# A change to a kernel

A Trainium2 kernel in raw Bass. Each change is traced through the code before it is run; then its result is given, and at the end why.

## The inputs

From the reference program:

~~~python
kernel_name = 'mk_decoder_preln_d1_seqx_r4_d2cd27'
~~~

The reference program's inputs, by name, type and shape:

~~~text
x: float32 [16, 256, 256]
ctx_2048: float32 [16, 256, 512]
mask_BxS2_fk1: float32 [16, 256]
L0_attn_w_qkv: float32 [1024, 256]
L0_attn_w_gated: float32 [512, 256]
L0_attn_w_proj: float32 [256, 512]
L0_attn_decay: float32 [8]
L0_xattn_W_src: float32 [512, 512]
L0_xattn_b_src: float32 [512]
L0_xattn_W_tgt: float32 [256, 256]
L0_xattn_b_tgt: float32 [256]
L0_xattn_W_out: float32 [256, 512]
L0_xattn_b_out: float32 [256]
L0_ffn_rw1: float32 [256, 256]
L0_ffn_rb1: float32 [256]
L0_ffn_rw2: float32 [256, 8]
L0_ffn_rb2: float32 [8]
L0_ffn_ew1: float32 [8, 256, 512]
L0_ffn_eb1: float32 [8, 512]
L0_ffn_ew2: float32 [8, 512, 256]
L0_ffn_eb2: float32 [8, 256]
~~~

## The kernel

This version passes the check below. Parts that the changes do not touch are left out, as marked.

~~~python
import concourse.bass as bass
from concourse import mybir
from contextlib import ExitStack
B, T, D, CTX = 16, 256, 256, 512
P = 128
NT = B * T // P
TPB = T // P
KD, KC = D // P, CTX // P
NH = 8
DV = 512 // NH
DH = D // NH
HPG = P // DH
KV = 512 // P
E, H = 8, 512
KH = H // P
SC = T + P
# ... lines 17 to 23 stand in the diff
X_ITEMS = (["act", "dve", "act", "dve"] + ["act"] * 5 + ["act", "dve"] * 2 + ["act"] * 4 + ["act", "dve"] * 2
           + ["act", "act", "dve", "dve", "dve"])
(X_V, X_Y, X_T2, X_Q, X_S, X_P, X_RS, X_U, X_RB, X_O, X_NK) = (
# ... lines 27 to 29 left out
R_BANKS, X_BANKS, Z_BANKS = 3, 4, 1
TOPK = 2
# ... lines 32 to 37 stand in the diff
SCALE = DH ** -0.5
def previous(items, n, ring):
# ... lines 40 to 44 left out
def build(nc, x, ctxT, maskrow, maskcol, wqkT, wvT, wgT, wpT, decay, wsT, bsk, bsv, wtT, bt, woT, bo,
# ... lines 46 to 54 left out
    with ctx:
        def sb(name, shape, dt=f32, stack=None):
            return (stack or ctx).enter_context(nc.sbuf_tensor(name, shape, dt))
        def sem(name):
            return ctx.enter_context(nc.semaphore(name))
        psum = ctx.enter_context(nc.psum_tensor("psum", [P, 8, BANK], f32))
        run = sb("run", [P, E])
        base = sb("base", [P, E])
        pad = sb("pad", [P, ROW])
        iota_t = sb("iota_t", [P, FT])
        parity = sb("parity", [P, FT])
# ... lines 66 to 76 left out
        t_pad = sb("t_pad", [P, FT])
        tab_f = sb("tab_f", [P, FT])
        before_t = sb("before_t", [P, FT])
# ... lines 80 to 86 stand in the diff
        ident = sb("ident", [P, P])
# ... lines 88 to 96 stand in the diff
        rot_a = s1("rot_a", [P, TPB, 2 * D])
        rot_b = s1("rot_b", [P, TPB, 2 * D])
        vc = s1("vc", [P, TPB, 512])
        gate = s1("gate", [P, KV, T])
# ... lines 101 to 142 stand in the diff
        ones1 = s1("ones1", [2, P])
        ones1b = s1("ones1b", [P, P], bf16)
        iota8 = s1("iota8", [P, E])
        xc = s1("xc", [P, TPB, D])
        before = s1("before", [P, P], bf16)
        onesb = s1("onesb", [P, P], bf16)
        xn3 = s1("xn3", [P, TPB, ROW])
        ids = s1("ids", [P, NT])
# ... lines 151 to 155 left out
        mhalf = s1("mhalf", [P, TPB * NH])
        before_f = R[:, 5, 0:P]
# ... lines 158 to 163 stand in the diff
        rsum = s1("rsum", [P, TPB, NH])
        rinv = s1("rinv", [P, TPB, NH])
# ... lines 166 to 175 left out
        wt = s1("wt", [P, TPB, TOPK])
# ... lines 177 to 183 left out
        two = ctx
# ... lines 185 to 190 stand in the diff
        hT = s2("hT", [P, 2, 2, KH * P], f32r)
        yo = s2("yo", [P, 4, D])
        w_part = s2("w_part", [P, 2, TOPK])
# ... lines 194 to 200 stand in the diff
        r_by_dve = sem("r_by_dve")
# ... lines 202 to 209 left out
        wvc_done = sem("wvc_done")
        setup = sem("setup")
        ones_s = sem("ones_s")
        setup2 = sem("setup2")
        neg_done = sem("neg_done")
        rotab = sem("rotab")
        rot = sem("rot")
# ... lines 217 to 222 stand in the diff
        r1_s = sem("r1_s")
# ... lines 224 to 229 left out
        phase1 = sem("phase1")
# ... lines 231 to 263 left out
        picked = sem("picked")
# ... lines 265 to 271 stand in the diff
        mrow_in = sem("mrow_in")
# ... lines 273 to 308 left out
        def hold(eng):
            eng.sem_inc(held, 1)
        def rbank(n):
            return psum[:, n % R_BANKS, :]
        def xbank(n):
            return psum[:, R_BANKS + n % X_BANKS, :]
# ... lines 315 to 320 stand in the diff
            xv = x.rearrange("(n p) d -> p n d", p=P)
            outv = out.rearrange("(n p) d -> p n d", p=P)
            def load(name, dst, src):
                sp.dma_start(dst, src).then_inc(ld[name], 16)
# ... lines 325 to 347 stand in the diff
            def store_x2(b):
                sp.wait_ge(xc_s, b + 1)
                sp.dma_start(outv[:, tiles(b), :], xc[:]).then_inc(x2_out, 16)
# ... lines 351 to 363 stand in the diff
                context(b)
                sp.wait_ge(xa_used, b + 1)
                load_x(b + 1)
                store_x2(b - 1)
            sp.wait_ge(x_filled, x_item(B - 2, X_V[1]))
# ... lines 369 to 371 left out
            def weights(e):
                for n, src in enumerate((ew1, ew2)):
                    sp.dma_start(w12[:, e, n, 1, :].bitcast(f32), src[:, e, :]).then_inc(w_in[e], 16)
            sp.wait_ge(*r_read(B - 1, R_RB + 1))
            for e in range(EARLY):
                weights(e)
            sp.wait_ge(*x_read(B - 1, X_O))
# ... lines 379 to 385 stand in the diff
                at = sp.value_load(run_i[0:1, e:e + 1], min_val=e * CAP, max_val=e * CAP + B * T)
                sp.dma_start(slot_in[bass.ds(at, P), :], pad[:]).then_inc(padded, 16)
            sp.dma_start(slot_in[E * CAP:ROWS, :], pad[:]).then_inc(padded, 16)
            sp.wait_ge(tab_s, 4)
            sp.wait_ge(padded, 16 * (E + 1))
# ... lines 391 to 401 left out
            with sp.Fori(2, FT // 2) as h:
                for slot in range(2):
# ... lines 404 to 406 left out
                    sp.wait_ge(picked, i - 1)
                    hold(sp)
                    load_tile(i, slot)
        @block.tensor
# ... lines 411 to 416 stand in the diff
                        last = nc.tensor.transpose(bank[:, c * T + t * P:c * T + (t + 1) * P],
                                                   src[:, t, c * P:(c + 1) * P], ident[:])
                return last
            def filled(ring, ins):
                ins.then_inc({"r": r_filled, "x": x_filled, "z": z_filled}[ring], 1)
            def r_xt(b):
                pe.wait_ge(xn_s[0], b * TPB + TPB)
                pe.wait_ge(*r_free(b, R_XT))
                filled("r", transpose_rows(rbank(R_XT), xn, KD))
            def r_qk(b):
# ... lines 427 to 448 stand in the diff
                pe.wait_ge(rot, TPB * (b + 1))
                for n in range(2):
                    pe.wait_ge(*r_free(b, R_QT + n))
                    filled("r", transpose_rows(rbank(R_QT + n), rot_a[:, :, n * D:(n + 1) * D], KD))
            def r_scores(b, h):
                if h == 0:
                    pe.wait_ge(*r_read(b, R_KT))
                pe.wait_ge(*r_free(b, R_S[h]))
                g, r = h // HPG, DH * (h % HPG)
                o = rbank(R_S[h])
                mm(o[:, 0:T], kT[r:r + DH, g, 0:P], qT[r:r + DH, g, :], True, True)
                filled("r", mm(o[:, T:SC], kT[r:r + DH, g, P:T], qT[r:r + DH, g, P:T], True, True))
            def r_out(b):
# ... lines 462 to 472 left out
            def r_var(b):
                pe.wait_ge(sq_done, 2 * (b + 1))
                pe.wait_ge(*r_free(b, R_VAR))
                for t in range(TPB):
                    for g in range(KV):
                        last = mm(rbank(R_VAR)[:, t * NH:(t + 1) * NH], sq[:, g, t * P:(t + 1) * P], sel64[:, g, :],
# ... lines 479 to 488 stand in the diff
                for n in range(2):
                    pe.wait_ge(*r_free(b, R_RB + n))
                    for j in range(2):
                        last = mm(rbank(R_RB + n)[:, j * T:(j + 1) * T], sel8[:, 2 * n + j, :], gr[:], True, True)
                    filled("r", last)
# ... lines 494 to 501 left out
            def x_t2(b):
                pe.wait_ge(xn_s[1], TPB * (b + 1))
# ... lines 504 to 522 stand in the diff
                for g in range(KD):
# ... lines 524 to 540 left out
            def x_probs(b, t, r):
# ... lines 542 to 544 left out
                for s in range(TPB):
                    for g in range(KD):
                        last = nc.tensor.transpose(xbank(n)[:, (s * KD + g) * P:(s * KD + g + 1) * P],
# ... lines 548 to 557 stand in the diff
                pe.wait_ge(*x_free(b, X_U))
                for h in range(NH):
# ... lines 560 to 570 left out
            def x_out(b):
                pe.wait_ge(*x_read(b, X_RB))
                pe.wait_ge(*x_free(b, X_O))
                for t in range(TPB):
                    o = xbank(X_O)[:, t * D:(t + 1) * D]
# ... lines 576 to 582 stand in the diff
                pe.wait_ge(*z_free(b, Z_T3))
                filled("z", transpose_rows(zbank, xn3, KD))
# ... lines 585 to 610 left out
            def turn(i, r, x, z):
# ... lines 612 to 655 left out
                if x: x_out(j)
# ... lines 657 to 678 stand in the diff
                for k in range(KD):
# ... lines 680 to 722 left out
            pe.sem_inc(xT_f, 2)
            pe.sem_inc(l1_f, 2)
# ... lines 725 to 731 stand in the diff
            step(1, 0, 1, out=False)
# ... lines 733 to 744 left out
        def _(dve):
# ... lines 746 to 754 left out
            def norm_rows(b, n, rows, dst):
                dve.wait_ge(rstd_s[n], b + 1)
                for t in range(TPB):
                    V.tensor_scalar(dst[:, t, :], rows[:, t, :], mv[:, n, t, 0:1], rstd[:, n, t:t + 1],
                                    ALU.subtract, ALU.mult).then_inc(xn_s[n], 1)
            def r_norm1a(b):
                dve.wait_ge(xa_in, 16 * (b + 1))
                norm_stats(b, 0, xa)
            def r_norm1b(b):
# ... lines 764 to 769 stand in the diff
                    p = rbank(R_QK + t)
                    V.tensor_tensor(rot_a[:, t, :], p, rc[:, t, :], ALU.mult).then_inc(rotab, 1)
# ... lines 772 to 777 left out
            def r_gate(b, n):
                dve.wait_ge(th_g, 2 * b + n + 1)
                V.scalar_tensor_tensor(gate[:, 2 * n:2 * n + 2, :].rearrange("p a s -> p (a s)"),
                                       gate[:, 2 * n:2 * n + 2, :].rearrange("p a s -> p (a s)"), 1.0,
                                       rbank(R_G[n]), ALU.add, ALU.mult).then_inc(r_by_dve, 1)
            def r_decay(b, heads):
                for h in heads:
                    dve.wait_ge(r_filled, r_item(b, R_S[h]))
                    V.tensor_tensor(R[:, h, :], rbank(R_S[h])[:, 0:SC], DM[:, h, :], ALU.mult
                                    ).then_inc(r_by_dve, 1)
            def r_z(b):
                for n in range(2):
                    dve.wait_ge(sq_done, 2 * b + n + 1)
                    V.tensor_tensor(gate[:, 2 * n:2 * n + 2, :].rearrange("p a s -> p (a s)"), rbank(R_O + n),
                                    gate[:, 2 * n:2 * n + 2, :].rearrange("p a s -> p (a s)"), ALU.mult
                                    ).then_inc(r_by_dve, 1)
            def r_var(b):
                dve.wait_ge(r_filled, r_item(b, R_VAR))
                V.tensor_scalar(gvt[:].rearrange("p t h -> p (t h)"), rbank(R_VAR)[:, 0:TPB * NH], EPS, 4.0,
                                ALU.add, ALU.mult).then_inc(r_by_dve, 1)
            def r_y(b):
                dve.wait_ge(*r_read(b, R_O + 1))
                for n in range(2):
                    dve.wait_ge(r_filled, r_item(b, R_RB + n))
                    V.tensor_tensor(yT[:, 2 * n:2 * n + 2, :].rearrange("p a s -> p (a s)"), rbank(R_RB + n),
                                    gate[:, 2 * n:2 * n + 2, :].rearrange("p a s -> p (a s)"), ALU.mult
                                    ).then_inc(r_by_dve, 1)
# ... lines 805 to 813 left out
            def x_k(b):
                dve.wait_ge(x_filled, x_item(b - 1, X_NK))
                dve.wait_ge(mrow_in, 16 * (b + 1))
                V.tensor_scalar(neg[:], mrow[:], 0.0, NEG, ALU.is_equal, ALU.mult).then_inc(neg_done, 1)
                for g in range(KD):
                    ins = V.scalar_tensor_tensor(k2T[:, g, :], xbank(X_NK)[:, g * T:(g + 1) * T], b_k[:, g:g + 1],
                                                 mrow[:], ALU.add, ALU.mult)
                ins.then_inc(x_by_dve, 1)
            def x_q(b):
                dve.wait_ge(x_filled, x_item(b, X_Q))
                for g in range(KD):
                    ins = V.scalar_tensor_tensor(q2T[:, g, :], xbank(X_Q)[:, g * T:(g + 1) * T], b_q[:, g:g + 1],
# ... lines 826 to 836 left out
            def x_probs(b, t, r):
                n = X_P[t] + r
                dve.wait_ge(x_filled, x_item(b, n))
                V.tensor_copy(pT[:, :, r::HPG, t * P:(t + 1) * P],
                              xbank(n).rearrange("p (s g t) -> p s g t", s=TPB, g=KD)).then_inc(x_by_dve, 1)
# ... lines 842 to 848 stand in the diff
                V.tensor_tensor(uT[:].rearrange("p g t -> p (g t)"), xbank(X_RB),
                                u_raw[:].rearrange("p g t -> p (g t)"), ALU.mult).then_inc(x_by_dve, 1)
            def x_x2(b):
                dve.wait_ge(x_filled, x_item(b, X_O))
# ... lines 853 to 915 left out
            def turn(i, r, x, z):
                j, k = i - 1, i - 2
# ... lines 918 to 923 stand in the diff
                if x: x_q(j)
                if r: r_gate(i, 0)
# ... lines 926 to 955 left out
            dve.sem_inc(x_by_dve, x_all_["dve"] - 1)
            dve.sem_inc(z_by_dve, z_all["dve"])
            V.memset(mhalf[:], -0.5)
            V.memset(ones1[:], 1.0).then_inc(ones_s, 1)
            dve.wait_ge(ones_s, 1)
# ... lines 961 to 966 stand in the diff
            dve.wait_ge(vmean_s, 1)
# ... lines 968 to 998 stand in the diff
            for e in range(4):
# ... lines 1000 to 1092 left out
        def _(act):
            A = nc.scalar
            def copy(dst, src, ring, name=None):
                A.activation(dst, src, ACT.Copy).then_inc({"r": r_by_act, "x": x_by_act, "z": z_by_act}[ring], 1)
            def flat(a):
# ... lines 1098 to 1104 stand in the diff
            def r_g(b, n):
                act.wait_ge(r_filled, r_item(b, R_G[n]))
                A.activation(flat(gate[:, 2 * n:2 * n + 2, :]), rbank(R_G[n]), ACT.Tanh, scale=0.5).then_inc(th_g, 1)
            def r_qkt(b):
                act.wait_ge(r_filled, r_item(b, R_QT))
                copy(flat(qT[:]), rbank(R_QT), "r")
                act.wait_ge(r_filled, r_item(b, R_KT))
                copy(flat(kT[:]), rbank(R_KT), "r")
            def r_sq(b):
                for n in range(2):
                    act.wait_ge(r_filled, r_item(b, R_O + n))
                    A.activation(flat(sq[:, 2 * n:2 * n + 2, :]), rbank(R_O + n), ACT.Square
# ... lines 1117 to 1123 stand in the diff
            def x_v(b, t):
                act.wait_ge(x_filled, x_item(b, X_V[t]))
                A.activation(v2[:, t, :], xbank(X_V[t])[:, 0:D], ACT.Copy, scale=mcol[:, bass.ds(b * TPB + t, 1)]
                             ).then_inc(x_by_act, 1)
            def x_exp(b, t, r):
# ... lines 1129 to 1132 left out
                for g in range(KD):
                    h = g * HPG + r
                    ins = A.activation(pr[:, h, :], xbank(n)[:, g * T:(g + 1) * T], ACT.Exp,
                                       bias=nmx[:, t, h:h + 1], scale=SCALE, accum_out=rsum[:, t, h:h + 1])
                ins.then_inc(x_by_act, 1)
            def x_probs(b, t, r):
                n = X_P[t] + r
                act.wait_ge(x_filled, x_item(b, n))
                for s in range(TPB):
                    ins = A.activation(pT[:, s, r::HPG, t * P:(t + 1) * P],
                                       xbank(n)[:, s * 2 * P:(s + 1) * 2 * P].rearrange("p (g t) -> p g t", g=KD),
                                       ACT.Copy)
# ... lines 1145 to 1151 stand in the diff
                act.wait_ge(z_filled, z_item(b, Z_T3))
                copy(flat(t3T[:]), zbank, "z")
            def z_r1(b):
                act.wait_ge(z_filled, z_item(b, Z_R1))
                for g in range(KD):
                    A.activation(r1th[:, g, :], zbank[:, g * T:(g + 1) * T], ACT.Tanh, bias=b_r1h[:, g:g + 1],
                                 scale=0.5)
                    ins = A.activation(r1[:, g, :], zbank[:, g * T:(g + 1) * T], ACT.Identity,
                                       bias=b_r1[:, g:g + 1])
# ... lines 1161 to 1164 left out
            def turn(i, r, x, z):
# ... lines 1166 to 1193 left out
            def high_weights(e):
                act.wait_ge(w_in[e], 2 * 16)
                for n in range(2):
                    A.activation(w12[:, e, n, 0, :], w12[:, e, n, 1, :].bitcast(f32), ACT.Copy).then_inc(hi_w, 1)
# ... lines 1198 to 1206 stand in the diff
            turn(B, False, True, True)
# ... lines 1208 to 1264 left out
        def _(pool):
            G = nc.gpsimd
            def root(b, n):
# ... lines 1268 to 1271 left out
                G.tensor_tensor(rstd[:, n, :], veps[:, n, :], mhalf[:, 0:TPB], ALU.pow).then_inc(rstd_s[n], 1)
            def rotate(b):
                for t in range(TPB):
                    pool.wait_ge(*r_read(b, R_QK + t))
                    G.tensor_tensor(rot_a[:, t, :], rot_a[:, t, :], rot_b[:, t, :], ALU.add).then_inc(rot, 1)
# ... lines 1277 to 1289 stand in the diff
                for t in range(TPB):
# ... lines 1291 to 1293 left out
            def turn(i, r, x, z):
                if r: root(i, 0)
                if x: root(i - 1, 1)
# ... lines 1297 to 1306 stand in the diff
            turn(B, False, True, True)
            turn(B + 1, False, False, True)
            pool.drain().then_inc(phase1, 1)
            def add_tile(i, half, k):
# ... lines 1311 to 1319 left out
                if not isinstance(i, int) or i > 1:
                    pool.wait_ge(added[1 - slot], others)
                    hold(pool)
                elif i == 1:
# ... lines 1324 to 1329 stand in the diff
                add_tile(k, k // 2, k)
            with pool.Fori(1, FT // 4) as turn:
# ... lines 1332 to 1336 left out
def shape_constants():
# ... lines 1338 to 1342 left out
    half = D // 2
# ... lines 1344 to 1352 left out
    rot_c = np.concatenate(cs, 1).reshape(TPB, P, 2 * D).transpose(1, 0, 2)
    rot_s = np.concatenate(sn, 1).reshape(TPB, P, 2 * D).transpose(1, 0, 2)
    delta = (np.arange(P)[:, None] == np.arange(T)).astype(f) * f(DH ** -0.5)
    v = np.arange(512).reshape(KV, P)
    head = v // DV
    sel64 = (head[:, :, None] == np.arange(NH)).astype(f).transpose(1, 0, 2) / f(DV)
    sel8 = (head[None] == np.arange(NH)[:, None, None]).astype(f)
# ... lines 1360 to 1366 stand in the diff
            "parity_in": np.tile(np.arange(FT) % 2, (P, 1)).astype(f),
            "ids_in": np.arange(B * T, dtype=f).reshape(NT, P).T,
            "base_in": np.tile(np.arange(E, dtype=f) * f(CAP), (P, 1))}
def kernel(**inputs):
# ... lines 1371 to 1375 left out
    def chunks(w):
        return w.reshape(w.shape[0] // P, P, w.shape[1]).transpose(1, 0, 2)
# ... lines 1378 to 1380 left out
    wsrc, bsrc = a["L0_xattn_W_src"], a["L0_xattn_b_src"]
    mask = a["mask_BxS2_fk1"]
    arrays = {
        "x": a["x"].reshape(B * T, D),
        "ctxT": a["ctx_2048"].reshape(B, T, KC, P).transpose(0, 3, 2, 1).reshape(B, P, KC * T),
        "maskrow": mask, "maskcol": mask.reshape(NT, P).T,
# ... lines 1387 to 1395 stand in the diff
        "ew2": a["L0_ffn_ew2"].reshape(E, KH, P, D).transpose(2, 0, 1, 3).reshape(P, E, KH * D), "eb2": a["L0_ffn_eb2"].reshape(P, E * D // P),
# ... lines 1397 to 1408 left out
~~~

## The check

Each version is built for the chip and then run in the instruction-level simulator with its race detector on. The run must end, and the outputs must be finite and agree with the reference within bounds. A version can fail by a data race, a semaphore race, a deadlock, NaN or inf, wrong values, a read of memory that it has not written, or a refusal by the build. The simulator fills memory that was never written with NaN and refuses most reads of bytes that still belong to an earlier tile. The race detector takes semaphore waits and drains, with what follows from them, as order. Queue order serves between TensorE's matmuls and transposes, except in the row-tile case below; on another engine it does not order a compute instruction's write after an earlier compute instruction's read, whatever the distance. It also counts as data races, when nothing orders them, two engines on one PSUM bank and 32-partition quadrant, reads included; two matmuls from different row tiles of one tiling mode into one bank and quadrant; and two Pool instructions in which different Q7 cores both read or both write the same 16 partitions, the cores being counted from each operand's start partition. A wait on an engine's compute instruction covers its earlier compute instructions. Most reads of SBUF or PSUM bytes last written under another tensor's name are refused, padding included.

## Change 1, to the kernel above

~~~diff
--- before.py
+++ after.py
@@ -17,7 +17,7 @@
 EPS = 1e-5
 BANK = 512
 NEG = -1e30
-R_ITEMS = (["act"] + ["dve"] * 3 + ["act"] * 3 + ["dve"] * 5 + ["act"] + ["dve"] * 4 + ["dve"] * 3 + ["act"]
+R_ITEMS = (["dve"] * 4 + ["act"] * 3 + ["dve"] * 5 + ["act"] + ["dve"] * 4 + ["dve"] * 3 + ["act"]
            + ["dve"] * 2)
 (R_XT, R_QK, R_G, R_QT, R_KT, R_V, R_S, R_O, R_VAR, R_GT, R_RB) = (
     0, 1, (3, 9), 4, 5, (6, 12), (7, 8, 10, 11, 13, 14, 15, 16), 17, 19, 20, 21)
@@ -32,6 +32,7 @@
 CAP = B * T + P
 FT = (TOPK * B * T + E * (P - 1)) // P
 FT += -FT % 4
+CONSTS = 17
 EARLY = 4
 ROWS = E * CAP + P
 C_ID, C_W, C_E, ROW = D, D + 1, D + 3, D + 4
@@ -80,7 +81,6 @@
         before_i = sb("before_i", [P, FT], i32)
         run_i = sb("run_i", [P, E], i32)
         tab = sb("tab", [P, 3, FT], i32)
-        bias = sb("bias", [2, E * (H + D)], f32r)
         b_raw = sb("b_raw", [P, E * (H + D) // P])
         b_parts = sb("b_parts", [P, 2, E * (H + D) // P], f32r)
         ones2 = sb("ones2", [2, P], f32r)
@@ -88,9 +88,9 @@
         one = ExitStack()
         def s1(name, shape, dt=f32):
             return sb(name, shape, dt, one)
-        w_qk = s1("w_qk", [P, KD, 2 * D])
-        w_vc = s1("w_vc", [P, KD, 512])
-        w_g = s1("w_g", [P, KD, 512])
+        w_qk = s1("w_qk", [P, 2, KD, 2 * D], f32r)
+        w_vc = s1("w_vc", [P, 2, KD, 512], f32r)
+        w_g = s1("w_g", [P, 2, KD, 512], f32r)
         rc = s1("rc", [P, TPB, 2 * D])
         rs = s1("rs", [P, TPB, 2 * D])
         DM = s1("DM", [P, NH, SC])
@@ -101,42 +101,49 @@
         R = s1("R", [P, NH, SC])
         sq = s1("sq", [P, KV, T])
         w_p = s1("w_p", [P, KV, D])
-        w_s = s1("w_s", [P, KC, 2 * D])
+        w_s = s1("w_s", [P, 2, KC, 2 * D], f32r)
         w_t = s1("w_t", [P, KD, D])
         w_o = s1("w_o", [P, 2 * KD, D])
         b_k = s1("b_k", [P, KD])
         b_q = s1("b_q", [P, KD])
         sel64 = s1("sel64", [P, KV, NH])
-        sel8 = s1("sel8", [NH, KV, P])
-        selh = s1("selh", [NH, KD, P])
+        sel8 = s1("sel8", [2 * NH, KV, P], f32r)
+        selh = s1("selh", [2 * NH, KD, P], f32r)
         xa = s1("xa", [P, TPB, D])
         xr = s1("xr", [P, TPB, D])
         xb = s1("xb", [P, TPB, D])
         xn = s1("xn", [P, TPB, D])
         xn2 = s1("xn2", [P, TPB, D])
-        xnT = s1("xnT", [P, KD, T])
+        xnT = s1("xnT", [P, 2, KD, T], f32r)
         qT = s1("qT", [P, KD, T])
         kT = s1("kT", [P, KD, T])
         yT = s1("yT", [P, KV, T])
         t2T = s1("t2T", [P, KD, T])
-        ctx_sb = s1("ctx_sb", [P, KC, T])
+        ctx_raw = s1("ctx_raw", [P, KC, T])
+        ctx_sb = s1("ctx_sb", [P, 2, KC, T], f32r)
         mrow = s1("mrow", [P, T])
         neg = s1("neg", [P, T], bf16)
         k2T = s1("k2T", [P, KD, T])
         q2T = s1("q2T", [P, KD, T])
         v2 = s1("v2", [P, TPB, D])
-        riT = s1("riT", [NH, T])
+        riT = s1("riT", [2 * NH, T], f32r)
         pr = s1("pr", [P, NH, T])
         pT = s1("pT", [P, TPB, NH, T])
+        pT_flat = pT[:].rearrange("p a h t -> p (a h t)")
+        qk_raw, g_raw, vc_raw = (pT_flat[:, n * KD * 512:(n + 1) * KD * 512] for n in range(3))
+        sel8_raw = pT_flat[0:2 * NH, 3 * KD * 512:3 * KD * 512 + KV * P]
+        selh_raw = pT_flat[0:2 * NH, 3 * KD * 512 + KV * P:3 * KD * 512 + (KV + KD) * P]
+        s_raw = pr[:].rearrange("p h t -> p (h t)")
         u_raw = s1("u_raw", [P, KD, T])
         uT = s1("uT", [P, KD, T])
-        gr = s1("gr", [NH, T])
+        gr = s1("gr", [2 * NH, T], f32r)
         w_r1 = s1("w_r1", [P, KD, D])
         w_r2 = s1("w_r2", [P, KD, E])
         b_r1 = s1("b_r1", [P, KD])
         b_r1h = s1("b_r1h", [P, KD])
-        b_v = s1("b_v", [1, D])
-        b_o = s1("b_o", [1, D])
+        b_vo_raw = s1("b_vo_raw", [P, 2 * D // P])
+        b_vo_parts = s1("b_vo_parts", [P, 2, 2 * D // P], f32r)
+        b_vo = s1("b_vo", [2, 2 * D], f32r)
         b_r2 = s1("b_r2", [1, E])
         mcol = s1("mcol", [P, NT])
         dec = s1("dec", [P, NH])
@@ -158,6 +165,8 @@
         w_v = R[:, 0:3, :].rearrange("p h s -> p (h s)")[:, 0:KD * 512].rearrange("p (k v) -> p k v", k=KD)
         gvt = s1("gvt", [P, TPB, NH])
         grt = s1("grt", [P, TPB, NH])
+        gr_parts = s1("gr_parts", [P, TPB, 2, NH], f32r)
+        ri_parts = s1("ri_parts", [P, TPB, 2, NH], f32r)
         delta_sb = R[:, 4, 0:T]
         mx = s1("mx", [P, 2, NH])
         nmx = s1("nmx", [P, 2, NH])
@@ -185,6 +194,7 @@
         def s2(name, shape, dt=f32):
             return sb(name, shape, dt, two)
         w12 = s2("w12", [P, E, 2, 2, KD * H], f32r)
+        bias = s2("bias", [2, E * (H + D)], f32r)
         xt = s2("xt", [P, 2, ROW])
         xT = s2("xT", [P, 2, 2, KD * P], f32r)
         hid = s2("hid", [P, 2, H])
@@ -194,7 +204,7 @@
         w_tile = s2("w_tile", [P, FT])
         id_tile = s2("id_tile", [P, FT])
         yi = s2("yi", [P, 4], u32)
-        ld = {n: sem("ld_" + n) for n in ("x", "const", "wqk", "wv", "wg", "wp", "ws", "wt", "wo", "r", "ffn")}
+        ld = {n: sem("ld_" + n) for n in ("ident", "rot", "decay", "const", "wqk", "wv", "wg", "wp", "ws", "wt", "wo", "r", "ffn")}
         r_filled = sem("r_filled")
         x_filled = sem("x_filled")
         r_by_act = sem("r_by_act")
@@ -217,6 +227,17 @@
         th_g = sem("th_g")
         sq_done = sem("sq_done")
         gr_s = sem("gr_s")
+        grt_s = sem("grt_s")
+        rinv_s = sem("rinv_s")
+        xnT_hi = sem("xnT_hi")
+        ctx_hi = sem("ctx_hi")
+        ctx_lo = sem("ctx_lo")
+        vraw_s = sem("vraw_s")
+        const_hi = sem("const_hi")
+        const_lo = sem("const_lo")
+        sel_s = sem("sel_s")
+        bvo_s = sem("bvo_s")
+        bvo_in = sem("bvo_in")
         mx_s = sem("mx_s")
         nmx_s = sem("nmx_s")
         ri_s = sem("ri_s")
@@ -265,7 +286,6 @@
         yi_s = sem("yi_s")
         b_parts_s = sem("b_parts_s")
         bias_in = sem("bias_in")
-        bias_s = sem("bias_s")
         added = [sem(f"added{n}") for n in range(2)]
         freed = sem("freed")
         ctx_in = sem("ctx_in")
@@ -315,6 +335,7 @@
         zbank = psum[:, R_BANKS + X_BANKS, :]
         def tiles(b):
             return bass.ds(b * TPB, TPB)
+        C_QK, C_G, C_V, C_S = 1, 2, 3, 4
         block = ctx.enter_context(nc.Block())
         @block.sync
         def _(sp):
@@ -325,23 +346,28 @@
             def load_x(b):
                 sp.dma_start(xa[:], xv[:, tiles(b), :]).then_inc(xa_in, 16)
             load_x(0)
-            for dst, src in ((ident, ident_in), (rc, rot_c), (rs, rot_s), (dec, decay.partition_broadcast(P)),
-                             (sel64, sel64_in), (sel8, sel8_in), (selh, selh_in), (iota8, iota_in), (before_f, before_in), (base, base_in), (mcol, maskcol),
-                             (b_k, bsk), (b_q, bt), (b_r1, rb1), (b_v, bsv), (b_o, bo), (b_r2, rb2), (pad, pad_in), (ids, ids_in),
-                             (iota_t, iota_t_in), (parity, parity_in)):
-                load("const", dst[:], src)
-            load("const", delta_sb, delta)
-            load("wqk", w_qk[:], wqkT)
+            load("ident", ident[:], ident_in)
+            load("wqk", qk_raw.rearrange("p (k f) -> p k f", k=KD), wqkT)
+            load("rot", rc[:], rot_c)
+            load("rot", rs[:], rot_s)
+            load("wg", g_raw.rearrange("p (k f) -> p k f", k=KD), wgT)
             load("wv", w_v, wvT)
-            load("wg", w_g[:], wgT)
-            load("wp", w_p[:], wpT)
-            load("ws", w_s[:], wsT)
-            load("wt", w_t[:], wtT)
-            load("wo", w_o[:], woT)
-            load("r", w_r1[:], rw1)
+            load("decay", dec[:], decay.partition_broadcast(P))
+            load("decay", delta_sb, delta)
+            consts = [(sel64[:], sel64_in), (sel8_raw.rearrange("p (g v) -> p g v", g=KV), sel8_in), (before_f, before_in),
+                      (selh_raw.rearrange("p (g v) -> p g v", g=KD), selh_in), (iota8[:], iota_in), (base[:], base_in), (mcol[:], maskcol),
+                      (b_k[:], bsk), (b_q[:], bt), (b_r1[:], rb1), (b_vo_raw[:, 0:D // P], bsv),
+                      (b_vo_raw[:, D // P:], bo), (b_r2[:], rb2), (pad[:], pad_in), (ids[:], ids_in),
+                      (iota_t[:], iota_t_in), (parity[:], parity_in)]
+            assert len(consts) == CONSTS
+            for dst, src in consts[0:3]:
+                load("const", dst, src)
+            load("ws", s_raw.rearrange("p (k f) -> p k f", k=KC), wsT)
+            for dst, src in consts[3:]:
+                load("const", dst, src)
             load("r", w_r2[:], rw2)
             def context(b):
-                sp.dma_start(ctx_sb[:], ctxT[bass.ds(b, 1)].rearrange("a p f -> (a p) f")
+                sp.dma_start(ctx_raw[:], ctxT[bass.ds(b, 1)].rearrange("a p f -> (a p) f")
                              .rearrange("p (c s) -> p c s", c=KC)).then_inc(ctx_in, 16)
                 sp.dma_start(mrow[:], maskrow[bass.ds(b, 1)].rearrange("a s -> (a s)").partition_broadcast(P)
                              ).then_inc(mrow_in, 16)
@@ -351,13 +377,12 @@
             context(0)
             sp.wait_ge(xa_used, 1)
             load_x(1)
-            n1 = E * H // P
-            load("ffn", b_raw[:, 0:n1], eb1)
-            load("ffn", b_raw[:, n1:], eb2)
-            sp.wait_ge(b_parts_s, 2)
-            for part in range(2):
-                sp.dma_start(bias[part:part + 1, 0:E * H].bitcast(f32), b_parts[:, part, 0:n1].bitcast(f32)).then_inc(bias_in, 16)
-                sp.dma_start(bias[part:part + 1, E * H:].bitcast(f32), b_parts[:, part, n1:].bitcast(f32)).then_inc(bias_in, 16)
+            load("wp", w_p[:], wpT)
+            load("wt", w_t[:], wtT)
+            load("wo", w_o[:], woT)
+            load("r", w_r1[:], rw1)
+            load("ffn", b_raw[:, 0:E * H // P], eb1)
+            load("ffn", b_raw[:, E * H // P:], eb2)
             with sp.Fori(1, B - 1) as b:
                 sp.wait_ge(x_filled, x_item(b - 1, X_V[1]))
                 sp.wait_ge(*x_read(b - 1, X_Q))
@@ -379,7 +404,7 @@
             for e in range(EARLY, E):
                 weights(e)
             store_x2(B - 1)
-            sp.wait_ge(ld["const"], 22 * 16)
+            sp.wait_ge(ld["const"], CONSTS * 16)
             sp.dma_start(out[B * T:B * T + P, :], pad[:, 0:D]).then_inc(x2_out, 16)
             sp.wait_ge(pads_s, 1)
             for e in range(E):
@@ -411,6 +436,13 @@
         def _(pe):
             def mm(o, l, r, first, last):
                 return nc.tensor.matmul(o, l, r, start=first, stop=last)
+            PAIRS = ((0, 0), (0, 1), (1, 0))
+            def product(o, chunks, left, right, ends=True):
+                for k in range(chunks):
+                    for n, (a, w) in enumerate(PAIRS):
+                        last = mm(o, left(k, a), right(k, w), k == 0 and n == 0,
+                                  ends and k == chunks - 1 and n == 2)
+                return last
             def transpose_rows(bank, src, chunks):
                 for c in range(chunks):
                     for t in range(TPB):
@@ -427,22 +459,23 @@
                 pe.wait_ge(*r_read(b, R_XT))
                 for t in range(TPB):
                     pe.wait_ge(*r_free(b, R_QK + t))
-                    for k in range(KD):
-                        last = mm(rbank(R_QK + t), xnT[:, k, t * P:(t + 1) * P], w_qk[:, k, :], k == 0, k == KD - 1)
+                    last = product(rbank(R_QK + t), KD, lambda k, a: xnT[:, a, k, t * P:(t + 1) * P],
+                                   lambda k, a: w_qk[:, a, k, :])
                     filled("r", last)
             def r_v(b, t, half):
                 if half == 0:
                     pe.wait_ge(*r_free(b, R_V[t]))
-                last = mm(rbank(R_V[t]), xnT[:, half, t * P:(t + 1) * P], w_vc[:, half, :], half == 0, half == KD - 1)
+                for n, (a, w) in enumerate(PAIRS):
+                    last = mm(rbank(R_V[t]), xnT[:, a, half, t * P:(t + 1) * P], w_vc[:, w, half, :],
+                              half == 0 and n == 0, half == KD - 1 and n == 2)
                 if half == KD - 1:
                     filled("r", last)
             def r_g(b, n, half):
                 if half == 0:
                     pe.wait_ge(*r_free(b, R_G[n]))
                 g = 2 * n + half
-                for k in range(KD):
-                    last = mm(rbank(R_G[n])[:, half * T:(half + 1) * T], w_g[:, k, g * P:(g + 1) * P],
-                              xnT[:, k, :], k == 0, k == KD - 1)
+                last = product(rbank(R_G[n])[:, half * T:(half + 1) * T], KD,
+                               lambda k, a: w_g[:, a, k, g * P:(g + 1) * P], lambda k, a: xnT[:, a, k, :])
                 if half == 1:
                     filled("r", last)
             def r_qkt(b):
@@ -479,10 +512,11 @@
                                   g == 0, g == KV - 1)
                 filled("r", last)
             def r_gt(b):
-                pe.wait_ge(gr_s, b + 1)
+                pe.wait_ge(gr_s, 2 * (b + 1))
                 pe.wait_ge(*r_free(b, R_GT))
                 for t in range(TPB):
-                    last = nc.tensor.transpose(rbank(R_GT)[0:NH, t * P:(t + 1) * P], grt[:, t, :], ident[:])
+                    last = nc.tensor.transpose(rbank(R_GT)[0:2 * NH, t * P:(t + 1) * P],
+                                               gr_parts[:, t].rearrange("p a h -> p (a h)").bitcast(f32), ident[:])
                 filled("r", last)
             def r_rb(b):
                 pe.wait_ge(*r_read(b, R_GT))
@@ -504,19 +538,18 @@
                 pe.wait_ge(*x_free(b, X_T2))
                 filled("x", transpose_rows(xbank(X_T2), xn2, KD))
             def x_k(b):
-                pe.wait_ge(ctx_in, 16 * (b + 1))
+                pe.wait_ge(ctx_lo, b + 1)
                 pe.wait_ge(*x_free(b - 1, X_NK))
                 for g in range(KD):
-                    for k in range(KC):
-                        last = mm(xbank(X_NK)[:, g * T:(g + 1) * T], w_s[:, k, g * P:(g + 1) * P], ctx_sb[:, k, :],
-                                  k == 0, k == KC - 1)
+                    last = product(xbank(X_NK)[:, g * T:(g + 1) * T], KC,
+                                   lambda k, a: w_s[:, a, k, g * P:(g + 1) * P], lambda k, a: ctx_sb[:, a, k, :])
                 filled("x", last)
             def x_v(b, t):
                 pe.wait_ge(*x_free(b, X_V[t]))
                 o = xbank(X_V[t])[:, 0:D]
-                for k in range(KC):
-                    mm(o, ctx_sb[:, k, t * P:(t + 1) * P], w_s[:, k, D:2 * D], k == 0, False)
-                filled("x", mm(o, ones1[0:1, :], b_v[:], False, True))
+                product(o, KC, lambda k, a: ctx_sb[:, a, k, t * P:(t + 1) * P], lambda k, a: w_s[:, a, k, D:2 * D],
+                        ends=False)
+                filled("x", mm(o, ones2[:], b_vo[:, 0:D], False, True))
             def x_q(b):
                 pe.wait_ge(*x_read(b, X_T2))
                 pe.wait_ge(*x_free(b, X_Q))
@@ -548,10 +581,11 @@
                                                    pr[:, g * HPG + r, s * P:(s + 1) * P], ident[:])
                 filled("x", last)
             def x_u(b):
-                pe.wait_ge(ri_s, b + 1)
+                pe.wait_ge(ri_s, 2 * (b + 1))
                 pe.wait_ge(*x_free(b, X_RS))
                 for t in range(TPB):
-                    last = nc.tensor.transpose(xbank(X_RS)[0:NH, t * P:(t + 1) * P], rinv[:, t, :], ident[:])
+                    last = nc.tensor.transpose(xbank(X_RS)[0:2 * NH, t * P:(t + 1) * P],
+                                               ri_parts[:, t].rearrange("p a h -> p (a h)").bitcast(f32), ident[:])
                 filled("x", last)
                 pe.wait_ge(*x_read(b, X_P[1] + 2))
                 pe.wait_ge(*x_read(b, X_P[1] + 3))
@@ -576,7 +610,7 @@
                     for k in range(2 * KD):
                         src = t2T if k < KD else uT
                         mm(o, src[:, k % KD, t * P:(t + 1) * P], w_o[:, k, :], k == 0, False)
-                    last = mm(o, ones1[0:1, :], b_o[:], False, True)
+                    last = mm(o, ones2[:], b_vo[:, D:2 * D], False, True)
                 filled("x", last)
             def z_t3(b):
                 pe.wait_ge(xn_s[2], TPB * (b + 1))
@@ -657,22 +691,45 @@
                 if r: r_gt(i)
                 if r: x_k(i)
                 if r: r_rb(i)
-            for n, k in (("const", 22), ("wqk", 1), ("wv", 1), ("wg", 1), ("wp", 1)):
+            pe.wait_ge(ld["ident"], 16)
+            pe.sem_inc(x_filled, len(X_ITEMS) - 1)
+            r_xt(0)
+            pe.wait_ge(const_lo, C_QK)
+            r_qk(0)
+            pe.wait_ge(const_lo, C_G)
+            r_g(0, 0, 0)
+            r_g(0, 0, 1)
+            r_qkt(0)
+            pe.wait_ge(const_lo, C_V)
+            r_v(0, 0, 0)
+            r_v(0, 0, 1)
+            r_scores(0, 0)
+            r_g(0, 1, 0)
+            r_scores(0, 1)
+            r_g(0, 1, 1)
+            r_scores(0, 2)
+            r_scores(0, 3)
+            r_v(0, 1, 0)
+            r_v(0, 1, 1)
+            for h in range(4, NH):
+                r_scores(0, h)
+            r_out(0)
+            pe.wait_ge(ld["const"], CONSTS * 16)
+            r_var(0)
+            r_gt(0)
+            pe.wait_ge(const_lo, C_S)
+            x_k(0)
+            pe.wait_ge(sel_s, 2)
+            r_rb(0)
+            for n, k in (("wp", 1), ("wt", 1), ("wo", 1), ("r", 2)):
                 pe.wait_ge(ld[n], 16 * k)
-            pe.wait_ge(setup, 1)
-            pe.wait_ge(wvc_done, KD)
-            pe.wait_ge(ld["ws"], 16)
-            pe.sem_inc(x_filled, len(X_ITEMS) - 1)
-            turn(0, True, False, False)
-            for n, k in (("wt", 1), ("wo", 1), ("r", 2)):
-                pe.wait_ge(ld[n], 16 * k)
+            pe.wait_ge(bvo_in, 4 * 16)
             turn(1, True, True, False)
             with pe.Fori(2, B) as i:
                 turn(i, True, True, True)
             turn(B, False, True, True)
             turn(B + 1, False, False, True)
             pe.drain().then_inc(phase1, 1)
-            PAIRS = ((0, 0), (0, 1), (1, 0))
             def turn_rows(i, half, slot):
                 pe.wait_ge(xt_in[slot], 16 * (half + 1))
                 pe.wait_ge(xT_lo, done(i - 2))
@@ -725,7 +782,7 @@
             pe.sem_inc(hT_f, 2)
             pe.sem_inc(l2_f, 2)
             pe.wait_ge(tab_s, 4)
-            pe.wait_ge(bias_s, 1)
+            pe.wait_ge(bias_in, 4 * 16)
             turn_rows(0, 0, 0)
             pe.wait_ge(lo_w, 2 * E)
             step(0, 0, 0, out=False, turned=False)
@@ -764,6 +821,11 @@
                 if not isinstance(b, int) or b > 0:
                     dve.wait_ge(r_filled, r_item(b - 1, R_XT))
                 norm_rows(b, 0, xa, xn)
+            def r_low(b):
+                dve.wait_ge(xnT_hi, b + 1)
+                V.tensor_tensor(xnT[:, 1].rearrange("p c s -> p (c s)"), rbank(R_XT),
+                                xnT[:, 0].rearrange("p c s -> p (c s)").bitcast(f32), ALU.subtract
+                                ).then_inc(r_by_dve, 1)
             def r_rotate(b):
                 for t in range(TPB):
                     dve.wait_ge(r_filled, r_item(b, R_QK + t))
@@ -842,7 +904,12 @@
             def x_rinv(b):
                 dve.wait_ge(*x_read(b, X_S[1][3]))
                 V.reciprocal(rinv[:].rearrange("p t h -> p (t h)"), rsum[:].rearrange("p t h -> p (t h)")
-                             ).then_inc(ri_s, 1)
+                             ).then_inc(rinv_s, 1)
+                dve.wait_ge(rinv_s, b + 1)
+                V.tensor_copy(ri_parts[:, :, 0, :], rinv[:]).then_inc(ri_s, 1)
+                dve.wait_ge(ri_s, 2 * b + 1)
+                V.tensor_tensor(ri_parts[:, :, 1, :], rinv[:], ri_parts[:, :, 0, :].bitcast(f32), ALU.subtract
+                                ).then_inc(ri_s, 1)
             def x_u(b):
                 dve.wait_ge(*x_read(b, X_U))
                 dve.wait_ge(x_filled, x_item(b, X_RB))
@@ -918,6 +985,7 @@
                 if r: r_norm1a(i)
                 if r: r_norm1b(i)
                 if x: x_x1(j)
+                if r: r_low(i)
                 if x: x_norm2(j)
                 if z: z_r1(k)
                 if r: r_rotate(i)
@@ -961,6 +1029,16 @@
             V.tensor_copy(ones2[:], ones1[0:2, :])
             V.memset(ones1b[:], 1.0)
             V.memset(onesb[:], 1.0).then_inc(setup, 1)
+            def low_const(n, w, raw):
+                dve.wait_ge(const_hi, n)
+                flat_w = w.rearrange("p a k f -> p a (k f)")
+                V.tensor_tensor(flat_w[:, 1], raw, flat_w[:, 0].bitcast(f32), ALU.subtract
+                                ).then_inc(const_lo, 1)
+            r_norm1a(0)
+            r_norm1b(0)
+            low_const(C_QK, w_qk[:], qk_raw)
+            r_low(0)
+            low_const(C_G, w_g[:], g_raw)
             dve.wait_ge(ld["wv"], 16)
             V.tensor_reduce(vmean[:].rearrange("p k h -> p (k h)"), w_v.rearrange("p k (h j) -> p (k h) j", h=NH), AX.X,
                             ALU.add).then_inc(vmean_s, 1)
@@ -968,31 +1046,48 @@
             V.tensor_scalar(vmean[:], vmean[:], 1.0 / DV, None, ALU.mult).then_inc(vmean_s, 1)
             dve.wait_ge(vmean_s, 2)
             for k in range(KD):
-                V.tensor_tensor(w_vc[:, k, :].rearrange("p (h j) -> p h j", h=NH),
+                V.tensor_tensor(vc_raw[:, k * 512:(k + 1) * 512].rearrange("p (h j) -> p h j", h=NH),
                                 w_v[:, k, :].rearrange("p (h j) -> p h j", h=NH),
                                 vmean[:, k, :].unsqueeze(2).to_broadcast([P, NH, DV]), ALU.subtract
                                 ).then_inc(wvc_done, 1)
-            dve.wait_ge(ld["const"], 22 * 16)
-            dve.wait_ge(ld["r"], 32)
-            V.tensor_copy(run[:], base[:])
-            V.tensor_copy(before[:], before_f)
-            V.tensor_scalar(b_r1h[:], b_r1[:], 0.5, None, ALU.mult)
-            V.tensor_scalar(w_r2[:], w_r2[:], 0.5, None, ALU.mult).then_inc(setup2, 1)
+            dve.wait_ge(ld["rot"], 2 * 16)
+            r_rotate(0)
+            low_const(C_V, w_vc[:], vc_raw)
+            dve.wait_ge(ld["decay"], 2 * 16)
             for h in range(NH):
                 V.tensor_tensor_scan(DM[:, h, 0:T], dec[:, h:h + 1].to_broadcast([P, T]), delta_sb, 0.0,
                                      ALU.mult, ALU.add).then_inc(dm_scan, 1)
             dve.wait_ge(dm_scan, NH)
             V.tensor_copy(DM[:, :, T:SC], DM[:, :, 0:P]).then_inc(dm_done, 1)
             dve.wait_ge(dm_done, 1)
-            turn(0, True, False, False)
+            r_gate(0, 0)
+            dve.wait_ge(ld["const"], CONSTS * 16)
+            dve.wait_ge(ld["r"], 16)
+            V.tensor_copy(run[:], base[:])
+            V.tensor_copy(before[:], before_f).then_inc(setup2, 1)
+            V.tensor_scalar(b_r1h[:], b_r1[:], 0.5, None, ALU.mult)
+            V.tensor_scalar(w_r2[:], w_r2[:], 0.5, None, ALU.mult).then_inc(setup2, 1)
+            dve.wait_ge(setup2, 2)
+            r_decay(0, (0, 1))
+            r_gate(0, 1)
+            r_decay(0, range(2, NH))
+            V.tensor_copy(sel8[:].rearrange("p g v -> p (g v)"), sel8_raw).then_inc(sel_s, 1)
+            V.tensor_copy(selh[:].rearrange("p g v -> p (g v)"), selh_raw).then_inc(sel_s, 1)
+            r_z(0)
+            r_var(0)
+            low_const(C_S, w_s[:], s_raw)
+            V.tensor_copy(b_vo_parts[:, 0, :], b_vo_raw[:]).then_inc(bvo_s, 1)
+            dve.wait_ge(bvo_s, 1)
+            V.tensor_tensor(b_vo_parts[:, 1, :], b_vo_raw[:], b_vo_parts[:, 0, :].bitcast(f32), ALU.subtract
+                            ).then_inc(bvo_s, 1)
+            x_k(0)
+            r_y(0)
             dve.wait_ge(ld["ffn"], 2 * 16)
             V.tensor_copy(b_parts[:, 0, :], b_raw[:]).then_inc(b_parts_s, 1)
             dve.wait_ge(b_parts_s, 1)
             V.tensor_tensor(b_parts[:, 1, :], b_raw[:], b_parts[:, 0, :].bitcast(f32), ALU.subtract
                             ).then_inc(b_parts_s, 1)
             turn(1, True, True, False)
-            dve.wait_ge(bias_in, 4 * 16)
-            V.tensor_copy(bias[:], bias[:].bitcast(f32)).then_inc(bias_s, 1)
             with dve.Fori(2, B) as i:
                 turn(i, True, True, True)
             turn(B, False, True, True)
@@ -1098,7 +1193,7 @@
                 return a.rearrange("p c s -> p (c s)")
             def r_xt(b):
                 act.wait_ge(r_filled, r_item(b, R_XT))
-                copy(flat(xnT[:]), rbank(R_XT), "r")
+                A.activation(flat(xnT[:, 0]), rbank(R_XT), ACT.Copy).then_inc(xnT_hi, 1)
             def r_v(b, t):
                 act.wait_ge(r_filled, r_item(b, R_V[t]))
                 copy(vc[:, t, :], rbank(R_V[t]), "r")
@@ -1117,7 +1212,7 @@
                                  ).then_inc(sq_done, 1)
             def r_gt(b):
                 act.wait_ge(r_filled, r_item(b, R_GT))
-                copy(gr[:], rbank(R_GT)[0:NH, 0:T], "r")
+                copy(gr[:], rbank(R_GT)[0:2 * NH, 0:T], "r")
             def x_t2(b):
                 act.wait_ge(x_filled, x_item(b, X_T2))
                 copy(flat(t2T[:]), xbank(X_T2), "x")
@@ -1145,7 +1240,7 @@
                 ins.then_inc(x_by_act, 1)
             def x_u(b):
                 act.wait_ge(x_filled, x_item(b, X_RS))
-                copy(riT[:], xbank(X_RS)[0:NH, 0:T], "x")
+                copy(riT[:], xbank(X_RS)[0:2 * NH, 0:T], "x")
                 act.wait_ge(x_filled, x_item(b, X_U))
                 copy(flat(u_raw[:]), xbank(X_U), "x")
             def z_t3(b):
@@ -1198,9 +1293,24 @@
             act.sem_inc(r_by_act, r_all["act"])
             act.sem_inc(x_by_act, x_all_["act"])
             act.sem_inc(z_by_act, z_all["act"])
-            act.wait_ge(ld["const"], 22 * 16)
-            act.wait_ge(setup2, 1)
-            turn(0, True, False, False)
+            def high_const(w, raw, sem_, count):
+                act.wait_ge(sem_, count)
+                flat_w = w.rearrange("p a k f -> p a (k f)")
+                A.activation(flat_w[:, 0], raw, ACT.Copy).then_inc(const_hi, 1)
+            high_const(w_qk[:], qk_raw, ld["wqk"], 16)
+            r_xt(0)
+            high_const(w_g[:], g_raw, ld["wg"], 16)
+            high_const(w_vc[:], vc_raw, wvc_done, KD)
+            r_g(0, 0)
+            r_qkt(0)
+            r_v(0, 0)
+            r_g(0, 1)
+            high_const(w_s[:], s_raw, ld["ws"], 16)
+            r_v(0, 1)
+            r_sq(0)
+            r_gt(0)
+            act.wait_ge(ld["const"], CONSTS * 16)
+            act.wait_ge(setup2, 2)
             turn(1, True, True, False)
             with act.Fori(2, B) as i:
                 turn(i, True, True, True)
@@ -1277,13 +1387,29 @@
             def groups(b):
                 pool.wait_ge(*r_read(b, R_VAR))
                 G.tensor_tensor(grt[:].rearrange("p t h -> p (t h)"), gvt[:].rearrange("p t h -> p (t h)"),
-                                mhalf[:], ALU.pow).then_inc(gr_s, 1)
+                                mhalf[:], ALU.pow).then_inc(grt_s, 1)
+                pool.wait_ge(grt_s, b + 1)
+                hold(pool)
+                G.tensor_copy(gr_parts[:, :, 0, :], grt[:]).then_inc(gr_s, 1)
+                pool.wait_ge(gr_s, 2 * b + 1)
+                G.tensor_tensor(gr_parts[:, :, 1, :], grt[:], gr_parts[:, :, 0, :].bitcast(f32), ALU.subtract
+                                ).then_inc(gr_s, 1)
             def keep_x(b):
                 pool.wait_ge(xn_s[0], TPB * (b + 1))
                 if not isinstance(b, int) or b > 0:
                     pool.wait_ge(*x_read(b - 1, X_Y))
                 hold(pool)
                 G.tensor_copy(xr[:], xa[:]).then_inc(xa_used, 1)
+            def split_context(b):
+                pool.wait_ge(ctx_in, 16 * (b + 1))
+                hold(pool)
+                G.tensor_copy(ctx_sb[:, 0].rearrange("p c s -> p (c s)"),
+                              ctx_raw[:].rearrange("p c s -> p (c s)")).then_inc(ctx_hi, 1)
+                pool.wait_ge(ctx_hi, b + 1)
+                G.tensor_tensor(ctx_sb[:, 1].rearrange("p c s -> p (c s)"),
+                                ctx_raw[:].rearrange("p c s -> p (c s)"),
+                                ctx_sb[:, 0].rearrange("p c s -> p (c s)").bitcast(f32), ALU.subtract
+                                ).then_inc(ctx_lo, 1)
             def scatter(b):
                 pool.wait_ge(pos_s, b + 1)
                 hold(pool)
@@ -1297,10 +1423,16 @@
                 if r: keep_x(i)
                 if r: rotate(i)
                 if z: scatter(i - 2)
+                if r: split_context(i)
                 if r: groups(i)
                 if x: root(i - 1, 2)
             pool.wait_ge(setup, 1)
             turn(0, True, False, False)
+            pool.wait_ge(bvo_s, 2)
+            for part in range(2):
+                for n in range(2):
+                    pool.dma_start(b_vo[part:part + 1, n * D:(n + 1) * D],
+                                   b_vo_parts[:, part, n * D // P:(n + 1) * D // P]).then_inc(bvo_in, 16)
             turn(1, True, True, False)
             with pool.Fori(2, B) as i:
                 turn(i, True, True, True)
@@ -1324,6 +1456,11 @@
                     pool.wait_ge(added[0], 16)
                 G.indirect_dma_start(out[:, :], bass.IndirectOffsetOnAxis(ap=yi[:, k:k + 1], axis=0),
                                      yo[:, k, :], None, compute_op=ALU.add).then_inc(added[slot], 16)
+            pool.wait_ge(phase1, 4)
+            pool.wait_ge(b_parts_s, 2)
+            for part in range(2):
+                pool.dma_start(bias[part:part + 1, 0:E * H], b_parts[:, part, 0:E * H // P]).then_inc(bias_in, 16)
+                pool.dma_start(bias[part:part + 1, E * H:], b_parts[:, part, E * H // P:]).then_inc(bias_in, 16)
             pool.sem_inc(freed, 4)
             pool.wait_ge(x2_out, 16 * (B + 1))
             for k in range(4):
@@ -1360,7 +1497,7 @@
     selh = ((np.arange(D) // DH).reshape(1, KD, P) == np.arange(NH)[:, None, None]).astype(f)
     iota = np.tile(np.arange(E, dtype=f), (P, 1))
     return {"rot_c": rot_c, "rot_s": rot_s, "delta": delta, "ident_in": np.eye(P, dtype=f),
-            "sel64_in": sel64, "sel8_in": sel8, "selh_in": selh, "iota_in": iota,
+            "sel64_in": sel64, "sel8_in": np.concatenate([sel8, sel8]), "selh_in": np.concatenate([selh, selh]), "iota_in": iota,
             "iota_t_in": np.tile(np.arange(FT, dtype=f), (P, 1)),
             "before_in": np.triu(np.ones((P, P), f), 1),
             "pad_in": np.where(np.arange(ROW)[None, :] == C_ID, B * T + np.arange(P)[:, None], 0).astype(f),
@@ -1387,9 +1524,9 @@
         "wqkT": chunks(np.concatenate([halves(wqkv[0:D]), halves(wqkv[D:2 * D])], 0).T),
         "wvT": chunks(wqkv[2 * D:].T), "wgT": chunks(a["L0_attn_w_gated"].T), "wpT": chunks(a["L0_attn_w_proj"].T),
         "decay": a["L0_attn_decay"], "wsT": chunks(wsrc.T), "bsk": bsrc[0:D].reshape(KD, P).T,
-        "bsv": bsrc[D:].reshape(1, D), "wtT": chunks(a["L0_xattn_W_tgt"].T),
+        "bsv": bsrc[D:].reshape(P, D // P), "wtT": chunks(a["L0_xattn_W_tgt"].T),
         "bt": a["L0_xattn_b_tgt"].reshape(KD, P).T, "woT": chunks(a["L0_xattn_W_out"].T),
-        "bo": a["L0_xattn_b_out"].reshape(1, D), "rw1": chunks(a["L0_ffn_rw1"]),
+        "bo": a["L0_xattn_b_out"].reshape(P, D // P), "rw1": chunks(a["L0_ffn_rw1"]),
         "rb1": a["L0_ffn_rb1"].reshape(KD, P).T, "rw2": chunks(a["L0_ffn_rw2"]), "rb2": a["L0_ffn_rb2"].reshape(1, E),
         "ew1": a["L0_ffn_ew1"].reshape(E, KD, P, H).transpose(2, 0, 1, 3).reshape(P, E, KD * H),
         "eb1": a["L0_ffn_eb1"].reshape(P, E * H // P),
~~~

### Trace

1. Hunks in order.
- `R_ITEMS`: item 0 (`R_XT`) goes from act to dve. `CONSTS = 17`.
- `bias` moves to the `s2` stack.
- `w_qk`, `w_vc`, `w_g`, `w_s`, `xnT`, `ctx_sb` become two-part f32r. `sel8`, `selh`, `riT`, `gr` take 16 rows in f32r. `ctx_raw`, `b_vo*`, `gr_parts`, `ri_parts` are added. Raw weights are staged in `pT` and `pr`.
- New semaphores: `grt_s`, `rinv_s`, `xnT_hi`, `ctx_hi`, `ctx_lo`, `vraw_s`, `const_hi`, `const_lo`, `sel_s`, `bvo_s`, `bvo_in`, and `ld` entries `ident`, `rot`, `decay`. `bias_s` is removed.
- Sync: loads are reordered; `w_r2` loads before `context(0)`, and `w_p`, `w_t`, `w_o`, `w_r1`, `b_raw` load after `xa_used`.
- PE: `product` over three part pairs; 16-row transposes; turn 0 written out.
- DVE: `r_low`, split `x_rinv`, turn 0 written out with setup work in between.
- ACT: `high_const`, `r_xt` to `xnT_hi`, turn 0 written out.
- Pool: split `groups`, `split_context`, `b_vo` and `bias` DMAs.
- Host: doubled `sel8_in` and `selh_in`, reshaped biases.

2. Ring counts. The new list is items 0–3 dve, 4–6 act, 7–11 dve, 12 act, 13–16 dve, 17–19 dve, 20 act, 21–22 dve. `r_low` increments `r_by_dve` for item 0, and the turn puts it before `r_rotate`, items 1 and 2. ACT's `r_xt` no longer touches `r_by_act`. The counts agree with the list.

3. Bank of `R_XT`: can ACT and DVE read it together? DVE runs `dve.wait_ge(xnT_hi, b + 1)` first, so the reads are ordered. Overwriting `xnT` at b+1 follows `r_filled` of the new transposes, which follow PE's reads of b. That closes.

4. Staging sizes. `pT` holds 2*8*256 = 4096 floats; the raw pieces end at 3072 + 512 + 256 = 3840. `pr` holds 2048 and `s_raw` needs 4*512 = 2048. All pieces keep the tensor's own name. `x_probs` and `x_exp` overwrite them in turn 1, after PE has waited on `const_lo` (4) and `sel_s` (2), so the readers are finished.

5. Does the hand-written turn 0 deadlock?
- DVE does norm, waits `const_hi` 1 (ACT after `ld["wqk"]`), then `r_low(0)` waits `xnT_hi` 1. PE's `r_xt(0)` needs `ident` and `xn_s`. ACT's second and third `high_const` need `ld["wg"]` and `wvc_done` 2.
- DVE reaches the `wvc` subtraction before `r_rotate(0)` and depends on nothing of ACT's after its second `high_const`. ACT then runs `r_g(0, 0)`; DVE's `r_gate(0, 0)` waits `th_g` 1.
- PE's item 6, in bank 0, needs item 3 read by that gate. Item 9 needs item 6, read by ACT's `r_v(0, 0)`. DVE increments 7, 8, 9, 10, 11, 13–16 in ring order.
- `gr_s` 2 comes from Pool after `split_context(0)`, fed by `ctx_in`. No cycle appears.

6. Reuse of `R`. `w_v` lies in rows 0–2, `delta_sb` in row 4, `before_f` in row 5. `r_decay(0, ...)` writes these on DVE after DVE reads. `low_const(C_V)` waits `const_hi` 3, which follows `wvc_done` 2; `dm_scan` 8 is waited on; `setup2` 2 covers the copy of `before_f`. Each write after a read has its wait.

7. Context split. `context(b)` rewrites `ctx_raw` after `x_filled` of `X_V[1]` at b-1; PE reached that only after `ctx_lo`, so Pool's reads are done. Pool rewrites `ctx_sb` after `ctx_in`, itself after the same PE fill. Good for b = 1, 8 and 15 alike.

8. `groups` and `x_rinv`: `gr_s` runs 2b+1, then 2b+2, both from Pool; `ri_s` likewise from DVE. PE waits for the even value. One engine raises each, so no wait can be met by another source.

9. f32r DMAs. `b_vo` and `bias` are issued from Pool. The Trainium skill's DMA page says a float32r destination always casts and that cast is SWDGE only, so Pool is the legal queue. `bvo_in` and `bias_in` are waited at the full 64. Both parts of the source are complete through `bvo_s` 2 and `b_parts_s` 2.

10. The `ld` semaphores, each against its increments. `const`: 17 loads, waits of 17*16. `rot` 2 and `decay` 2: full waits. `wqk`, `wg`, `wv`, `ws`, `ident`: one load each. `ffn`: 2, full. `r`: two loads, `load("r", w_r2[:], rw2)` and later `load("r", w_r1[:], rw1)`, total 32. PE waits 32, but DVE has `dve.wait_ge(ld["r"], 16)`, where the earlier text waited 32.

11. Can the second load's increments meet that 16? Between the two issues Sync runs `context(0)`, `sp.wait_ge(xa_used, 1)` and `load_x(1)`. `xa_used` comes from Pool's `keep_x(0)`, which waits `xn_s[0]` ≥ 2 from DVE's `norm_rows`. DVE reaches that long before its `ld["r"]` wait, and nothing in the chain waits for `w_r2`. So `w_r1` may be in flight while `w_r2` is, and before DVE's wait is satisfied.

12. Does the shared Sync queue order them? The DMA page says completion is not FIFO per issuing engine, and that two in-flight DMAs on one semaphore can fill a count before the first has landed. DVE could then run `V.tensor_scalar(w_r2[:], w_r2[:], 0.5, ...)` on bytes still being written. The wait for 16 can be met by a mixture of both loads' increments, so this stays open.

13. Space. The `one` stack grows about 30 KiB and `bias` leaves about 24 KiB; the base total depends on left-out lines and cannot be formed. The early `w12` slots, 64 KiB, still fall within buffers declared before `w_s`.

14. Weighing: ring, banks, aliasing and startup order hold in the printed lines. The one open fault is `dve.wait_ge(ld["r"], 16)`, a partial wait on a semaphore raised by two unordered DMAs. A detector that follows waits as order should report it at startup, before any wrong `w_r2` shows. The forecast is a semaphore race; the remaining chance is that same-queue increments are accepted as ordered.

Verdict before the run: it fails with a semaphore race (chance of passing: 20 in 100).

### Result

The version failed with a semaphore race.

~~~text
SemaphoreRace: DVE (I-3473) waits for semaphore $111 ld_r >= 16, which can be met by SP (I-79) (incremented it to 16) and also by SP (I-87) (incremented it to 32): on hardware the wait may pass after either.
~~~

## Trying a fix

Steps 10 to 12 found this fault. DVE's (I-3473) wait for `ld_r >= 16` counts the `w_r2` load, SP (I-79), but SP (I-87), the `w_r1` load, raises 16 to 32 unordered with it. Counting `w_r2` in `const`, always waited in full, cures it without another semaphore.

~~~diff
--- before.py
+++ after.py
@@ -33,5 +33,5 @@
 FT = (TOPK * B * T + E * (P - 1)) // P
 FT += -FT % 4
-CONSTS = 17
+CONSTS = 18
 EARLY = 4
 ROWS = E * CAP + P
@@ -359,5 +359,5 @@
                       (b_k[:], bsk), (b_q[:], bt), (b_r1[:], rb1), (b_vo_raw[:, 0:D // P], bsv),
                       (b_vo_raw[:, D // P:], bo), (b_r2[:], rb2), (pad[:], pad_in), (ids[:], ids_in),
-                      (iota_t[:], iota_t_in), (parity[:], parity_in)]
+                      (iota_t[:], iota_t_in), (parity[:], parity_in), (w_r2[:], rw2)]
             assert len(consts) == CONSTS
             for dst, src in consts[0:3]:
@@ -366,5 +366,4 @@
             for dst, src in consts[3:]:
                 load("const", dst, src)
-            load("r", w_r2[:], rw2)
             def context(b):
                 sp.dma_start(ctx_raw[:], ctxT[bass.ds(b, 1)].rearrange("a p f -> (a p) f")
@@ -722,5 +721,5 @@
             pe.wait_ge(sel_s, 2)
             r_rb(0)
-            for n, k in (("wp", 1), ("wt", 1), ("wo", 1), ("r", 2)):
+            for n, k in (("wp", 1), ("wt", 1), ("wo", 1), ("r", 1)):
                 pe.wait_ge(ld[n], 16 * k)
             pe.wait_ge(bvo_in, 4 * 16)
@@ -1063,5 +1062,4 @@
             r_gate(0, 0)
             dve.wait_ge(ld["const"], CONSTS * 16)
-            dve.wait_ge(ld["r"], 16)
             V.tensor_copy(run[:], base[:])
             V.tensor_copy(before[:], before_f).then_inc(setup2, 1)
~~~

`ld["r"]` then has one load and one full wait of 16. `const` has 18 loads, and its printed waits, on Sync, PE, DVE and ACT, use `CONSTS * 16`, which is 288; DVE's also covers the scaling of `w_r2`. All 18 are issued before `xa_used` is awaited, so no cycle arises, and no space is added. The remaining risk is a count in a left-out line, or a second race hidden behind this one. Chance of passing: 77 in 100.

The patched version passed the check.

The run confirms that the race on `ld["r"]` is gone and that no second fault followed; no hunk was tested alone, and the patched version was not run on a chip. The patch cures the fault, as `ld["r"]` now has one load. DVE already waited for `const`; The waits for `const` on PE before `r_var(0)`, on ACT and before Sync's store of `pad` now count `w_r2` too; on ACT this adds no order, since its wait for `setup2` at 2 follows the scaling of `w_r2` in any case. The change's load order stays.

## Why change 1 failed

The rule is the Trainium skill's DMA page: two DMAs in flight on one semaphore can fill a count before the first has fully landed, so where the later load is ordered neither after the wait nor after the first load's increment, only a count that all loads in flight must complete is proof. Before the change DVE waited for 32, the sum of both loads, ahead of the in-place scaling of `w_r2`. The change waits for 16 only, while both loads may be in flight, so by that rule a chip could scale stale or half-written `w_r2`; that was not run.

The trace in hindsight. Step 11 decided it, by tracing `xa_used` to `keep_x(0)` and finding no wait for `w_r2`; step 12 added the completion rule. The result settles step 12's "so this stays open", and the doubt in step 14 about same-queue increments: they were not accepted as order.

Step 8 holds for `gr_s` and `ri_s`: compute instructions of one engine raise each, and a wait on an engine's compute instruction covers its earlier compute instructions. Its argument does not carry over to `ld["r"]`: Sync issues both loads, but the DMAs raise the semaphore as they complete, and their completion does not follow the order of issue.

Step 13's base total and its place for the `w12` slots rested on left-out lines. Step 10's check of each count against its loads also explains why `const` could take one more load: the printed waits on it are for the full count, and in the patched version `CONSTS` carries all of them to 18.

To carry over. Where a wait on a shared DMA semaphore is for a partial count, check that each increment it does not count is ordered after that wait or after the increments it counts. If not, wait for the full count, hold the later load back until the count is confirmed, give the early load its own semaphore, or count it in one that is always waited in full.
